# A change to a kernel

A Trainium2 kernel in raw Bass. Each change is traced through the code before it is run; then its result is given, and at the end why.

## The inputs

From the reference program:

~~~python
kernel_name = 'mk_flamingo_gated_d1_seqx_r4_0a0707'
~~~

The reference program's inputs, by name, type and shape:

~~~text
x: float32 [4, 1024, 256]
ctx_768: float32 [4, 154, 192]
mask_BxS2_bk0: bool [4, 154]
g_xattn: float32 [1]
g_ffn: float32 [1]
L0_xattn_W_q: float32 [256, 512]
L0_xattn_W_k: float32 [192, 512]
L0_xattn_W_v: float32 [192, 512]
L0_xattn_W_o: float32 [512, 256]
L0_xattn_b_o: float32 [256]
L0_ffn_gate_w: float32 [32, 256]
L0_ffn_e_bias: float32 [32]
L0_ffn_up_w: float32 [32, 128, 256]
L0_ffn_down_w: float32 [32, 256, 128]
L0_ffn_shared_up_w: float32 [512, 256]
L0_ffn_shared_down_w: float32 [256, 512]
~~~

## The kernel

This version passes the check below. Parts that the changes do not touch are left out, as marked.

~~~python
from contextlib import ExitStack
import concourse.bass as bass
from concourse import mybir
F32 = mybir.dt.float32
BF16 = mybir.dt.bfloat16
I32 = mybir.dt.int32
U32 = mybir.dt.uint32
U8 = mybir.dt.uint8
ALU = mybir.AluOpType
ACT = mybir.ActivationFunctionType
AX_X = mybir.AxisListType.X
P = 128
EPS = 1e-5
BIG = 3.0e38
MASKED = 2.0 ** 100
RSQRT_MAGIC = 1597463007.0
ROUTED_SCALE = 2.5
N_TOK, D = 4096, 256
NB, J = 4, 154
NH, DH, INNER = 8, 64, 512
KC, MC = D // P, INNER // P
NE, NG, GE, TOPG, TOPK = 32, 8, 4, 4, 6
NT = N_TOK // P
TB = 4
NBLK = NT // TB
JP = 160
NCH = NH * JP // P
BANK_H = (3, 2, 3)
BANK_0 = (0, 3, 5)
HALVES = ((0, 4), (1, 5), (2, 6), (3, 7))
REGION = N_TOK + P
N_TILES = 224
N_PAIRS = N_TILES // 2
DUMMY = NE * REGION
KEY_0, V_SIZE = 32, INNER + 2 * P
WIN = KEY_0 + P + DH
V_AT = NT * D
K_AT = V_AT + NB * V_SIZE
PROB_AT = K_AT + MC * NB * J
Q_AT = PROB_AT + NCH * P
ATT_AT = Q_AT + MC * P
TAIL = NE * 512
MAPS = ([("k", 0, m) for m in range(MC)] + [("v", 0, 0), ("v", 0, 1)] + [("k", 1, m) for m in range(MC)]
        + [("v", b, n) for b in range(1, NB) for n in range(2)])
MAP_BANKS = (0, 1, 2, 3, 6, 5, 3, 5, 6, 7, 3, 5, 5, 5, 5, 5)
HEAD_MAPS = 6
MAP_SLOT = {0: (6, 7, 8, 9), 1: (10, 11), 2: (12,), 3: (13,), 4: (14,), 5: (15,)}
HEADS_BANK = (7, 6)
CHUNKS = (1, 2, 3, 6, 7, 8, 0, 4, 5, 9)
LOWER_KEYS = ((0, 1, INNER), (1, 1, INNER + P), (2, 3, 2 * P), (1, 2, 3 * P), (0, 0, 0), (3, 4, P))
UPPER_KEYS = ((2, 2, 2 * P), (1, 1, 3 * P), (2, 3, INNER), (3, 3, INNER + P), (0, 0, 0), (3, 4, P))
C_EYE, C_IOTA, C_BASE, C_TRI, C_CUM, C_TILE, C_EXP, C_SEG, C_PAD, C_DST = 0, 128, 160, 192, 320, 448, 672, 673, 674, 675
C_UP = C_DST + TB * TOPK
WARM = 56
AHEAD, STORE_LAG = 8, 15
R_ID, R_W, R_TO, R_BASE, ROW = D, D + TOPK, D + 2 * TOPK, D + 3 * TOPK, D + 3 * TOPK + 2
GAP, FULL = 5, 3
DVE_NORM = tuple(t for t in range(10, NT) if t % 4 in (2, 3))
ACT_NORM = tuple(t for t in range(10, NT) if t % 4 in (0, 1))
ROW_0 = DUMMY - TOPK * N_TOK
EARLY, EARLY_PAIRS, XT_EARLY = 10, 14, 16
SEG_END = (EARLY, EARLY, 12, 16, 20, 24, 28, 30, 31, NT)
NSEG = len(SEG_END)
NTAB = -(-NSEG // 4)
C_ALL = C_UP + 4 * NTAB
TABLES = [(4 * a, min(4, NSEG - 4 * a) * NE) for a in range(NTAB)]
DONE = [-(-((TOPK * P * t + NE * (P - 1)) // P) // 2) for t in SEG_END[:-1]]
assert (TOPK * P * EARLY - NE * (P - 1)) // P >= 2 * EARLY_PAIRS
PART_READY = {0: DONE[1], EARLY: DONE[2], 12: DONE[3], 16: DONE[4], 20: DONE[5], 24: DONE[6]}
PART_LOAD = {DONE[1] + 5 + 11 * t // 5: t for t in range(24)}
PART_LOAD.update({DONE[6] + 5 + 2 * i: 24 + i for i in range(4)})
STORED = sum(p + STORE_LAG < N_PAIRS for p in PART_LOAD)
N_EARLY, N_LAST = len(PART_LOAD), NT - SEG_END[6]
LATE = [(i, s) for i in range(FULL, NBLK) for s in range(8) if i >= GAP or s >= 4][:-2 * TB]
SHARED_STEP = {10 + 11 * k // 3: task for k, task in enumerate(LATE)}
LAST = NBLK - 1
def flamingo_block(nc, x, x_t, ctx_t, mask, g_xattn, g_ffn, w_q, w_k, w_v, w_o, b_o, gate_t, e_bias,
                   w_sh, w_moe, consts, out):
    x_tiles = x.rearrange("(t p) d -> p t d", p=P)
    out_tiles = out.rearrange("(t p) d -> t p d", p=P)
    rows = nc.dram_tensor("routed_rows", [DUMMY + NE * P + P, ROW], F32, kind="Internal").ap()
    parts = nc.dram_tensor("token_parts", [TOPK * N_TOK + N_TILES * P, D], F32, kind="Internal").ap()
    part_tiles = parts[0:TOPK * N_TOK, :].rearrange("(t p k) d -> t p (k d)", p=P, k=TOPK)
    with ExitStack() as ctx:
        def sb(name, shape, dt):
            return ctx.enter_context(nc.sbuf_tensor(name, shape, dt))
        def sem(name):
            return ctx.enter_context(nc.semaphore(name))
        ps = ctx.enter_context(nc.psum_tensor("ps", [P, 8, 512], F32))
        x_all = sb("x_all", [P, NT, D], F32)
# ... lines 91 to 97 left out
        up_sh = w_shared[:, 0:1024].rearrange("p (c s n) -> p c s n", c=KC, s=4)
# ... lines 99 to 143 left out
        x2t = [a.rearrange("p (c n) -> p c n", c=KC) for a in (
            hid_0[:, 0:1024], hid_0[:, 1024:2048], mid[:, 0:1024], mid[:, 1024:2048], mid[:, 2048:3072],
            mid[:, 12 * ROW:12 * ROW + 1024], mid[:, 12 * ROW + 1024:12 * ROW + 2048], att[:, 2816:3840])]
        sums = big[:, 512:512 + N_LAST * TOPK * D].rearrange("p (r k d) -> p r k d", r=N_LAST, k=TOPK)
        parts_sb = [a.rearrange("p (k d) -> p k d", k=TOPK) for a in (
            big[:, TAIL:TAIL + TOPK * D], big[:, TAIL + TOPK * D:TAIL + 2 * TOPK * D],
            x_n2[:, :, :].rearrange("p t d -> p (t d)")[:, 0:TOPK * D])]
# ... lines 151 to 193 left out
        cum = sb("cum", [P, NTAB], F32)
        excl = sb("excl", [P, NTAB], F32)
        skip = sb("skip", [P, NTAB], F32)
        row_i = sb("row_i", [1, N_TILES], I32)
        exp_i = sb("exp_i", [1, N_TILES], I32)
        end_i = sb("end_i", [1, NE], I32)
        used = x_n1[:, 0, 0:N_TILES + 16]
        need_i = sb("need_i", [1, 8], I32)
        flat = hid[:, :, :, :].rearrange("p a s n -> p (a s n)")
        wk, wv, wq, wo = [flat[:, i * 1024:(i + 1) * 1024].rearrange("p (c n) -> p c n", c=n)
                          for i, n in enumerate((2, 2, KC, MC))]
        ctx_w = mid[:, 0:2 * NB * WIN].rearrange("p (c b w) -> p c b w", c=2, b=NB)
        s_x = [sem(f"x_loaded_{i}") for i in range(4)]
        s_xt = [sem(f"x_t_loaded_{i}") for i in range(4)]
# ... lines 208 to 249 left out
        s_relu = sem("shared_relu")
# ... lines 251 to 254 left out
        s_acc2 = sem("late_shared_added")
# ... lines 256 to 271 left out
        s_need = sem("used_pairs_counted")
# ... lines 273 to 276 left out
        s_xts = sem("rows_t")
        s_ewu = sem("expert_up_weights_copied")
        s_eht = sem("expert_hidden_t")
        s_ey = [sem(f"expert_out_by_{e}") for e in ("act", "dve")]
        s_pick = sem("row_weights_ready")
        s_ys = [sem(f"expert_out_scattered_{i}") for i in range(8)]
        s_pl = [sem(f"parts_loaded_{i}") for i in range(3)]
        s_pl2 = [sem(f"late_parts_loaded_{i}") for i in range(N_LAST)]
        s_fin = sem("tile_finished")
        s_st = sem("output_stored")
        norm_sets = [x_n2[:, 0:TB, :], x_n2[:, TB:2 * TB, :], x_n2b, x_n2c]
        def normed_blk(b):
            return norm_sets[b % 3 if b < NBLK - 1 else 3]
        def normed(t):
            return normed_blk(t // TB)[:, t % TB, :]
        def x2t_bank(b, j):
            return 5 if j == 0 else 4
        def down_bank(t):
            return 4 if t >= NT - TB and t % 2 else 5
        def up_bank(i, s):
            return 4 if i < LAST else s
        def ring_row(p):
            return ring[:, p % AHEAD, :, :] if p % AHEAD < 6 else ring_end[:, p % AHEAD - 6, :, :]
        def xt(p):
            return xt_early[p % 2] if p < XT_EARLY else xt_late[:, p % 2, :]
        block = ctx.enter_context(nc.Block())
        def saved(eng, g):
            return (g + 2) // 2 if eng == 0 else (g + 1) // 2
        @block.sync
        def _(sp):
            def load_x(i):
                sp.dma_start(x_all[:, 8 * i:8 * i + 8, :], x_tiles[:, 8 * i:8 * i + 8, :]).then_inc(s_x[i], 16)
            def load_x_t(i):
                sp.dma_start(xt_in[:, 8 * i:8 * i + 8, :, :], x_t[:, 8 * i:8 * i + 8, :, :]).then_inc(s_xt[i], 16)
            def load_ctx(b):
                for c in range(2):
                    sp.dma_start(ctx_w[:, c, b:b + 2, KEY_0:KEY_0 + J],
                                 ctx_t[:, c, b * J:(b + 2) * J].rearrange("p (b j) -> p b j", b=2)).then_inc(s_ctx[b // 2], 16)
# ... lines 315 to 336 left out
            def pad_ends(q):
                sp.load(regs[q % 4], end_i[0:1, 4 * q:4 * q + 4])
                for j in range(4):
                    at = sp.snap(regs[q % 4][j], min_val=0, max_val=DUMMY)
                    sp.dma_start(rows[bass.ds(at, P), :], pad_row[:]).then_inc(s_zf, 16)
# ... lines 342 to 347 left out
            def load_rows(p):
                if p % 2 == 0:
                    sp.load(regs[p // 2 % 4], row_i[0:1, 2 * p:2 * p + 4])
                if p >= AHEAD:
                    sp.wait_ge(s_rt, p - AHEAD + 1)
                    sp.wait_ge(s_pick, (p - AHEAD) // 2 + 1)
                for j in range(2):
                    at = sp.snap(regs[p // 2 % 4][p % 2 * 2 + j], min_val=0, max_val=DUMMY + NE * P)
                    sp.dma_start(ring_row(p)[:, j, :], rows[bass.ds(at, P), :]).then_inc(s_ld[p % AHEAD], 16)
            def store(t):
                sp.wait_ge(s_fin, t + 1)
                sp.dma_start(out_tiles[t], x_all[:, t, :]).then_inc(s_st, 16)
            for p in range(N_PAIRS):
                if p == 2048 // (2 * ROW):
                    pad_ends(6)
                    sp.wait_ge(s_up, 4 * 5)
                if p == 8:
                    pad_ends(5)
                if p == 11:
                    pad_ends(7)
                if p == EARLY_PAIRS:
                    for i in range(3):
                        sp.wait_ge(s_sca[i], 16 * 24 * len(range(i, NBLK, 3)))
                    sp.wait_ge(s_zf, 16 * (NE + 1))
                load_rows(p)
                if p - STORE_LAG in PART_LOAD:
                    store(PART_LOAD[p - STORE_LAG])
            sp.wait_ge(s_need, 1)
            need = [sp.value_load(need_i[0:1, j:j + 1], min_val=32 * (N_PAIRS - NE // 2) // 8, max_val=32 * N_PAIRS // 8)
                    for j in range(8)]
            for j in range(8):
                sp.wait_ge(s_ys[j], need[j])
            for i in range(N_LAST):
                sp.dma_start(sums[:, i, :, :].rearrange("p k d -> p (k d)"), part_tiles[NT - N_LAST + i]).then_inc(s_pl2[i], 16)
            for u in range(STORED, NT - N_LAST):
                store(u)
            sp.wait_ge(s_st, 16 * NT)
        @block.gpsimd
        def _(pool):
# ... lines 387 to 400 left out
            def add_bias(t):
                pool.wait_ge(s_var, t // 2 + 1)
                nc.gpsimd.tensor_tensor(x_all[:, t, :], x_all[:, t, :], bias_o[:], ALU.add).then_inc(s_xb, 1)
            for t in range(8):
                add_bias(t)
            def normalise(T):
                pool.wait_ge(s_rs, T + 1)
                p3 = prob[T % 3].rearrange("p (h j) -> p h j", h=NH)[:, :, 0:J]
                nc.gpsimd.tensor_tensor(p3, p3, rsum[:, T % 2, :].unsqueeze(2).broadcast_to([P, NH, J]),
                                        ALU.mult).then_inc(s_pn, 1)
            def scatter(i):
                t, k = i // TOPK, i % TOPK
                if t % TB == 0 and k == 0:
                    pool.wait_ge(s_slot, t // TB + 1)
                nc.gpsimd.indirect_dma_start(
                    rows, bass.IndirectOffsetOnAxis(ap=slots[:, t, k:k + 1], axis=0), normed(t), None
                ).then_inc(s_sca[t // TB % 3], 16)
# ... lines 418 to 440 left out
            def two_rows(i):
                scatter(i)
                scatter(i + 1)
            first = (NT + 2 - 11) * TOPK
            two_rows(first)
            pool.wait_ge(s_rk, NBLK - 1)
            two_rows(first + 2)
            pool.wait_ge(s_up, 4)
# ... lines 449 to 459 left out
            two_rows(first + 16)
            pool.wait_ge(s_x2p, NBLK)
            two_rows(first + 18)
            pool.wait_ge(s_lg, NBLK)
            two_rows(first + 20)
            pool.wait_ge(s_lt, NBLK)
            two_rows(first + 22)
            pool.wait_ge(s_up, 11)
# ... lines 468 to 471 left out
            two_rows(first + 28)
            pool.wait_ge(s_rk, NBLK)
            two_rows(first + 30)
            pool.wait_ge(s_dn, 4)
# ... lines 476 to 497 left out
            for p in range(N_PAIRS):
                pool.wait_ge(s_ey[p % 2], p // 2 + 1)
                for j in range(2):
                    nc.gpsimd.indirect_dma_start(
                        parts, bass.IndirectOffsetOnAxis(ap=place[:, p // 2 % 8, p % 2 * 2 + j:p % 2 * 2 + j + 1], axis=0),
                        y_sb[p % 8][:, j * D:(j + 1) * D], None,
                        bounds_check=bound, oob_is_err=False).then_inc(s_ys[p % 8], 16)
        @block.scalar
        def _(act):
            A = nc.scalar
# ... lines 508 to 514 left out
            def save_q(T):
                act.wait_ge(s_hq, T + 1)
                A.activation(q_t[T % 2].rearrange("p m n -> p (m n)"), ps[:, 4, :], ACT.Copy).then_inc(s_q, 1)
            def save_map(g):
                kind, b, n = MAPS[g]
                act.wait_ge(s_mp, g + 1)
                if kind == "k":
                    A.activation(k_all[:, n, 2 * b * J:2 * (b + 1) * J], ps[:, MAP_BANKS[g], 0:2 * J], ACT.Copy,
                                 scale=DH ** -0.5).then_inc(s_ma, 1)
                else:
                    w = 2 * P if n else INNER
                    A.activation(v_all[b][:, INNER * n:INNER * n + w], ps[:, MAP_BANKS[g], 0:w], ACT.Copy).then_inc(s_ma, 1)
# ... lines 527 to 535 left out
            def exps(T, q):
                if q < 2:
                    act.wait_ge(s_max, 2 * T + q + 1)
                if q == 0 and T >= 3:
                    act.wait_ge(s_ptp, 2 * T - 4)
                for i in range(BANK_H[q]):
                    h = BANK_0[q] + i
                    ins = A.activation(prob[T % 3][:, h * JP:h * JP + J], ps[:, q, i * J:(i + 1) * J], ACT.Exp,
                                       bias=nmax[:, T % 2, h:h + 1], scale=rstd1[:, T:T + 1], accum_out=esum[:, T % 2, h:h + 1])
                ins.then_inc(s_exp, 1)
            def normalise(T):
                act.wait_ge(s_rs, T + 1)
                for h in range(NH):
                    p1 = prob[T % 3][:, h * JP:h * JP + J]
                    ins = A.activation(p1, p1, ACT.Copy, scale=rsum[:, T % 2, h:h + 1])
                ins.then_inc(s_pna, 1)
            def save_prob_t(T, g):
                if g <= 1:
                    act.wait_ge(s_ptp, 2 * T + g + 1)
                if g == 0 and T >= 1:
                    act.wait_ge(s_hq, T + 4)
                n = 256 if g == 2 else 512
                A.activation(prob_t[:, 512 * g:512 * g + n], ps[:, (3, 6, 3)[g], 0:n], ACT.Copy).then_inc(s_pt, 1)
            def save_heads(T):
                act.wait_ge(s_hq, T + 5)
                A.activation(att_t.rearrange("p (a n) -> p a n", a=2), ps[:, HEADS_BANK[1]:HEADS_BANK[0] + 1, D:2 * D],
                             ACT.Copy).then_inc(s_at, 1)
            def hidden(i, s):
                act.wait_ge(s_up, 4 * i + s + 1)
                if s == 0 and i >= 2:
                    act.wait_ge(s_dn, 2 * (i - 1))
                h = h_shared[i][:, s, :]
                A.activation(h, ps[:, s, :], ACT.Relu).then_inc(s_relu, 1)
                act.drain()
                A.activation(h, h, ACT.Square).then_inc(s_h, 1)
            def hidden_late(i, s):
                act.wait_ge(s_up, 4 * i + s + 1)
                if s == 0:
                    act.wait_ge(s_dn2, 4 * (i - FULL))
                h = h_late[:, s, :]
                A.activation(h, ps[:, up_bank(i, s), :], ACT.Relu).then_inc(s_relu, 1)
                act.drain()
                A.activation(h, h, ACT.Square).then_inc(s_h, 1)
            def save_x2t(b, j):
                act.wait_ge(s_x2p, b + 1)
                if b == NBLK - 1:
                    act.wait_ge(s_av, NT)
                A.activation(x2t[b][:, :, 256 * j:256 * j + 256].rearrange("p c (t n) -> p c t n", t=2),
                             ps[:, x2t_bank(b, j), :].rearrange("p (t c n) -> p c t n", t=2, c=KC), ACT.Copy).then_inc(s_x2t, 1)
            def logits_exp(b):
                act.wait_ge(s_lg, b + 1)
                if b >= 1:
                    act.wait_ge(s_lt, b)
                A.activation(exp_t[:], ps[:, 5, 0:P], ACT.Exp, scale=-1.0).then_inc(s_le, 1)
# ... lines 590 to 633 left out
            def save_rows_t(p):
                act.wait_ge(s_rt, p + 1)
                if p == 0:
                    act.wait_ge(s_sca[2], 16 * 24 * 2)
                if p == XT_EARLY:
                    act.wait_ge(s_sca[1], 16 * 24 * 3)
                A.activation(xt(p), ps[:, p % 2, :], ACT.Copy).then_inc(s_xts, 1)
            regs = [[act.alloc_register(f"act_exp_{i}_{j}") for j in range(4)] for i in range(2)]
            def copy_up(p):
                if p == 0:
                    act.wait_ge(s_row, 1)
                    for i in range(3):
                        act.wait_ge(s_we[i], 16)
                if p % 2 == 0:
                    act.load(regs[p // 2 % 2], exp_i[0:1, 2 * p:2 * p + 4])
                for j in range(2):
                    e = act.snap(regs[p // 2 % 2][p % 2 * 2 + j], min_val=0, max_val=NE - 1)
                    ins = A.activation(w_up[p % 2][:, j, :], w_exp[:, bass.ds(e, 1), 0:256].rearrange("p a n -> p (a n)"), ACT.Copy)
                ins.then_inc(s_ewu, 1)
            def save_out(p):
                act.wait_ge(s_ed, p + 1)
                act.wait_ge(s_pick, p // 2 + 1)
                if p == 6:
                    act.wait_ge(s_sca[1], 16 * 24 * 2)
                if p >= 8:
                    act.wait_ge(s_ys[p % 8], 32 * (p // 8))
                for j in range(2):
                    ins = A.activation(y_sb[p % 8][:, j * D:(j + 1) * D], ps[:, 6, j * D:(j + 1) * D], ACT.Copy,
                                       scale=pair_w[:, p // 2 % 8, j, 0:1])
                ins.then_inc(s_ey[0], 1)
            def load_parts(t):
                if t in PART_READY:
                    for i in range(8):
                        act.wait_ge(s_ys[i], 32 * -(-(PART_READY[t] - i) // 8))
                if t == 0:
                    act.wait_ge(s_dn2, 4)
                if t >= 3:
                    act.wait_ge(s_fin, t - 2)
                for k in range(0, TOPK, 2):
                    act.dma_start(parts_sb[t % 3][:, k:k + 2, :].rearrange("p k d -> p (k d)"),
                                  part_tiles[t][:, k * D:(k + 2) * D]).then_inc(s_pl[t % 3], 16)
            for p in range(2):
                save_rows_t(p)
                copy_up(p)
            for p in range(N_PAIRS + 2):
                if p + 2 < N_PAIRS:
                    save_rows_t(p + 2)
                    copy_up(p + 2)
                if p >= 2 and p % 2 == 0:
                    save_out(p - 2)
                if p in SHARED_STEP and SHARED_STEP[p][1] < 4:
                    hidden_late(*SHARED_STEP[p])
                if p in PART_LOAD:
                    load_parts(PART_LOAD[p])
            for s in range(4):
                hidden_late(LAST, s)
            for t in range(NT - N_LAST, NT):
                act.wait_ge(s_fin, t + 1)
                act.dma_start(out_tiles[t], x_all[:, t, :]).then_inc(s_st, 16)
        @block.vector
        def _(dve):
            V = nc.vector
            def newton(var, y, a, half, tmp):
                V.tensor_scalar(a, var, EPS, None, ALU.add)
                V.tensor_scalar(half, var, EPS, -0.5, ALU.add, ALU.mult)
                dve.drain()
                V.tensor_scalar(tmp.bitcast(I32), a.bitcast(I32), 1, None, ALU.logical_shift_right)
                dve.drain()
                V.tensor_scalar(y.bitcast(I32), tmp.bitcast(I32), -1.0, RSQRT_MAGIC, ALU.mult, ALU.add)
# ... lines 703 to 710 left out
            def constants():
                dve.wait_ge(s_const, 16 * 6)
                dve.wait_ge(s_tanh, 1)
                dve.wait_ge(s_mrow, 16)
                V.tensor_scalar(mask_bf[:].rearrange("p b j -> p (b j)"), mask_u8, -1.0, MASKED / DH, ALU.add, ALU.mult).then_inc(s_mask, 1)
                V.tensor_copy(tri_bf[:], cst[:, C_TRI:C_TRI + P])
                V.tensor_scalar(bias_o[:], bias_o[:], tanh_g[:, 0:1], None, ALU.mult)
                dve.wait_ge(s_clr, 1)
                V.memset(pad_row[:, R_BASE:R_BASE + 1], 1.0).then_inc(s_ready, 1)
            def stats(t):
                dve.wait_ge(s_x[t // 8], 16)
                for i in range(2):
                    ins = V.bn_stats(st1[:, t % 4 + i, :], x_all[:, t + i, :])
                ins.then_inc(s_var, 1)
                dve.drain()
                for i in range(2):
                    V.bn_aggr(mv1[:, t + i, :], st1[:, t % 4 + i, :])
            def norm_in_scale(a, b):
                dve.drain()
                n = slice(a, b)
                newton(mv1[:, n, 1], rstd1[:, n], nwt[:, 0, n], nwt[:, 1, n], nwt[:, 2, n])
            def save_map(g):
                kind, b, n = MAPS[g]
                dve.wait_ge(s_mp, g + 1)
                if kind == "k":
                    V.tensor_scalar(k_all[:, n, 2 * b * J:2 * (b + 1) * J], ps[:, MAP_BANKS[g], 0:2 * J], DH ** -0.5, None,
                                    ALU.mult).then_inc(s_mv, 1)
                else:
                    w = 2 * P if n else INNER
                    V.tensor_copy(v_all[b][:, INNER * n:INNER * n + w], ps[:, MAP_BANKS[g], 0:w]).then_inc(s_mv, 1)
# ... lines 741 to 751 left out
            def maxima(T, q):
                if q == 0:
                    dve.wait_ge(s_sc, T + 1)
                h, n = BANK_0[q], BANK_H[q]
                V.tensor_reduce(nmax[:, T % 2, h:h + n], ps[:, q, 0:n * J].rearrange("p (a j) -> p a j", a=n),
                                op=ALU.max, axis=AX_X, negate=True)
            def scale_maxima(T, a, b):
                dve.drain()
                V.tensor_scalar(nmax[:, T % 2, a:b], nmax[:, T % 2, a:b], rstd1[:, T:T + 1], None, ALU.mult).then_inc(s_max, 1)
            def invert(T):
                dve.wait_ge(s_exp, 3 * T + 3)
                V.reciprocal(rsum[:, T % 2, :], esum[:, T % 2, :]).then_inc(s_rs, 1)
            def normalise(T):
                p3 = prob[T % 3].rearrange("p (h j) -> p h j", h=NH)[:, :, 0:J]
                V.tensor_tensor(p3, p3, rsum[:, T % 2, :].unsqueeze(2).broadcast_to([P, NH, J]), ALU.mult).then_inc(s_pnv, 1)
            def residual_add(T):
                dve.wait_ge(s_av, T + 1)
                dve.wait_ge(s_xb, T + 1)
                V.tensor_tensor(x_all[:, T, :], ps[:, 7, 0:D], x_all[:, T, :], ALU.add).then_inc(s_x1, 1)
            def residual_stats(T):
                dve.drain()
                V.bn_stats(st2[:], x_all[:, T, :])
                dve.drain()
                V.bn_aggr(mv2[:, T % (2 * TB), :], st2[:])
            def norm_out(b):
# ... lines 777 to 808 left out
                for _ in range(2):
# ... lines 810 to 814 left out
                    dve.drain()
                if 3 <= b < NBLK - 1:
                    dve.wait_ge(s_x2p, b - 2)
                    dve.wait_ge(s_sca[b % 3], 16 * 24 * (b // 3))
                for i in range(TB):
                    T = TB * b + i
                    V.tensor_scalar(normed(T)[:, 0:D], x_all[:, T, :], mv[:, i, 0:1], rstd2[:, i:i + 1],
                                    ALU.subtract, ALU.mult).then_inc(s_xn2, 1)
            def add_shared(i, h):
                dve.wait_ge(s_dn, 2 * i + h + 1)
                x2 = x_all[:, TB * i + 2 * h:TB * i + 2 * h + 2, :].rearrange("p t d -> p (t d)")
                V.scalar_tensor_tensor(x2, ps[:, 6 + h, :], tanh_g[:, 1:2], x2, ALU.mult, ALU.add).then_inc(s_acc, 1)
            def add_late(t, done=None):
                dve.wait_ge(s_dn2, t - TB * FULL + 1)
                V.scalar_tensor_tensor(x_all[:, t, :], ps[:, down_bank(t), t % 2 * D:(t % 2 + 1) * D], tanh_g[:, 1:2], x_all[:, t, :],
                                       ALU.mult, ALU.add).then_inc(done or s_acc2, 1)
            first, other, low, chosen = [grp[:, i, :, :] for i in range(4)]
            def router_scores(b):
                dve.wait_ge(s_lt, b + 1)
                V.tensor_scalar(score[:].rearrange("p t e -> p (t e)"), ps[:, 5, 0:P], 1.0, None, ALU.add)
                dve.drain()
                V.reciprocal(score[:], score[:])
                dve.drain()
                V.tensor_tensor(biased[:], score[:], bias_e[:].unsqueeze(1).broadcast_to([P, TB, NE]), ALU.add)
# ... lines 839 to 926 left out
            for T in range(NT + 3):
# ... lines 928 to 950 left out
                if T % 4 == 2 and T >= 6:
                    norm_out((T - 6) // 4)
                if T % 4 == 0 and T >= 8:
                    router_select((T - 8) // 4)
                if T < NT:
                    invert(T)
                for g in MAP_SLOT.get(T, ()):
                    if g % 2:
                        save_map(g)
                if T == 2:
                    norm_in_scale(4, 16)
                if T == 7:
                    norm_in_scale(16, NT)
                if T % 4 == 3 and T >= 7:
                    router_scores((T - 7) // 4)
            add_shared(0, 0)
            add_shared(0, 1)
            router_scores(7)
# ... lines 969 to 998 left out
            for a, (_, n) in enumerate(TABLES):
                V.scalar_tensor_tensor(inside[0:n, a, 0:N_TILES], cst[0:n, C_TILE:C_TILE + N_TILES], cum[0:n, a:a + 1],
                                       inside[0:n, a, 0:N_TILES], ALU.is_lt, ALU.mult).then_inc(s_pst, 1)
            dve.wait_ge(s_tab, 1)
            V.tensor_tensor(tile_key[:], tile_key[:], ps[:, 5, 0:N_TILES], ALU.add)
            V.tensor_copy(exp_i[:], ps[0:1, 5, 256:256 + N_TILES])
            dve.drain()
            V.tensor_scalar(row_i[:], tile_key[0:1, :], -1.0, None, ALU.add).then_inc(s_row, 1)
            V.tensor_scalar(used[0:1, 0:N_TILES], tile_key[0:1, :], DUMMY + 0.5, None, ALU.is_lt)
            V.tensor_scalar(used[0:1, N_TILES:N_TILES + 8], iota_e[0:1, 0:8], -2.0, 15.0, ALU.mult, ALU.add)
            dve.drain()
            V.tensor_reduce(used[0:1, N_TILES + 8:N_TILES + 9], used[0:1, 0:N_TILES], op=ALU.add, axis=AX_X)
            dve.drain()
            V.tensor_scalar(need_i[:], used[0:1, N_TILES:N_TILES + 8], used[0:1, N_TILES + 8:N_TILES + 9], None, ALU.add)
            dve.drain()
            V.tensor_scalar(need_i[:], need_i[:], 4, None, ALU.logical_shift_right)
            dve.drain()
            V.tensor_scalar(need_i[:], need_i[:], 32.0, None, ALU.mult).then_inc(s_need, 1)
            add_shared(2, 0)
            add_shared(2, 1)
            def pick_rows(q):
                for p in (2 * q, 2 * q + 1):
                    dve.wait_ge(s_ld[p % AHEAD], 32 * (p // AHEAD + 1))
                    if q >= 8:
                        dve.wait_ge(s_ys[p % 8], 32 * (p // 8 - 1))
                at = 2 * q % AHEAD
                r = (ring[:, at:at + 2, :, :] if at < 6 else ring_end).rearrange("p a j d -> p (a j) d")
# ... lines 1026 to 1035 left out
            def relu_square(p):
                dve.wait_ge(s_eu, p + 1)
                h, r = ps[:, 2 + p % 2, 0:256], relu[p % 2]
                V.tensor_scalar(r, h, 0.0, None, ALU.max)
                dve.drain()
                V.scalar_tensor_tensor(h_t[p % 3], h, 0.0, r, ALU.max, ALU.mult).then_inc(s_eht, 1)
            def save_out(p):
                dve.wait_ge(s_ed, p + 1)
                if p == 7:
                    dve.wait_ge(s_sca[2], 16 * 24 * 2)
                if p >= 8:
                    dve.wait_ge(s_ys[p % 8], 32 * (p // 8))
                w = pair_w[:, p // 2 % 8, 2:4, 0]
                V.tensor_tensor(y_sb[p % 8].rearrange("p (j d) -> p j d", j=2),
                                ps[:, 7, :].rearrange("p (j d) -> p j d", j=2),
                                w.unsqueeze(2).broadcast_to([P, 2, D]), ALU.mult).then_inc(s_ey[1], 1)
            def add_parts(t, step):
                g = parts_sb[t % 3]
                if step == 0:
                    dve.wait_ge(s_pl[t % 3], 48 * (t // 3 + 1))
                    V.tensor_tensor(g[:, 0:3, :], g[:, 0:3, :], g[:, 3:6, :], ALU.add)
                elif step == 1:
                    V.tensor_tensor(g[:, 0, :], g[:, 0, :], g[:, 1, :], ALU.add)
                    V.tensor_tensor(x_all[:, t, :], x_all[:, t, :], g[:, 2, :], ALU.add)
                else:
                    V.tensor_tensor(x_all[:, t, :], x_all[:, t, :], g[:, 0, :], ALU.add).then_inc(s_fin, 1)
            for p in range(N_PAIRS + 2):
                if p < N_PAIRS:
# ... lines 1064 to 1070 left out
                for step in (2, 1, 0):
                    if p - 3 - step in PART_LOAD:
                        add_parts(PART_LOAD[p - 3 - step], step)
                        dve.drain()
            for p, t in PART_LOAD.items():
                for step in range(3):
                    if p + 3 + step > N_PAIRS + 1:
                        add_parts(t, step)
                        dve.drain()
            for i in range(N_LAST):
                t = NT - N_LAST + i
                g = sums[:, i, :, :]
                dve.wait_ge(s_pl2[i], 16)
                V.tensor_tensor(g[:, 0:3, :], g[:, 0:3, :], g[:, 3:6, :], ALU.add)
                dve.drain()
                V.tensor_tensor(g[:, 0, :], g[:, 0, :], g[:, 1, :], ALU.add)
                V.tensor_tensor(x_all[:, t, :], x_all[:, t, :], g[:, 2, :], ALU.add)
                dve.drain()
                V.tensor_tensor(x_all[:, t, :], x_all[:, t, :], g[:, 0, :], ALU.add)
                dve.drain()
            for t in range(NT - N_LAST, NT):
                add_late(t, s_fin)
        @block.tensor
        def _(pe):
            M = nc.tensor.matmul
            pe.wait_ge(s_ones, 1)
            for i in range(WARM):
                M(ps[:, 4, 0:P], ones_bf[:], ones_bf[:], start=True, stop=True)
            pe.wait_ge(s_clr, 1)
            pe.wait_ge(s_wk, 16)
            def queries(T):
                if T % 8 == 0:
                    pe.wait_ge(s_xt[T // 8], 16)
                if T >= 1:
                    pe.wait_ge(s_q, T)
                if T >= 9 and T % TB == 1:
                    pe.wait_ge(s_x2t, 2 * ((T - 9) // TB) + 2)
                for m in range(MC):
                    for c in range(KC):
                        ins = M(ps[:, 4, m * P:(m + 1) * P], wq[:, c, m * P:(m + 1) * P], xt_in[:, T, c, :],
                                start=c == 0, stop=c == KC - 1, skip_group_check=True)
                return ins
            def two_heads(h, c):
                return wv[:, c, :].rearrange("p (g n) -> p g n", g=2)[:, :, h * DH:(h + 1) * DH]
            def map_half(b, bank, half, h, key, at, c):
                return M(ps[half * DH:(half + 1) * DH, bank, at:at + P], ctx_w[:, c, b, KEY_0 + key:KEY_0 + key + DH], two_heads(h, c),
                         start=c == 0, stop=c == 1, skip_group_check=True)
            def values_map(b, bank):
                for h, key, at in ((0, 0, 0), (3, KEY_0, P)):
                    for c in range(2):
                        M(ps[:, bank, at:at + P], ctx_w[:, c, b, KEY_0 + key:KEY_0 + key + P], two_heads(h, c), start=c == 0,
                          stop=c == 1, skip_group_check=True)
                for h, low, high, at in ((2, DH, 0, 2 * P), (1, KEY_0 + DH, KEY_0, 3 * P)):
                    for c in range(2):
                        map_half(b, bank, 0, h, low, at, c)
                        ins = map_half(b, bank, 1, h, high, at, c)
                return ins
            def ends_map(b, bank):
                for h, key, at in ((0, P, 0), (1, -KEY_0, P)):
                    for c in range(2):
                        map_half(b, bank, 0, h, key, at, c)
                        ins = map_half(b, bank, 1, h + 2, key, at, c)
                return ins
# ... lines 1134 to 1164 left out
            def bank_free(T, q):
                if T >= 1:
                    pe.wait_ge(s_exp, 3 * T - 2 + q)
            def mask_row(b, q):
                r = slice(0, DH) if q == 0 else slice(DH, 2 * DH)
                return M(ps[:, q, 0:BANK_H[q] * J].rearrange("p (h j) -> p h j", j=J), ones_bf[r, :],
                         mask_bf[r, b:b + 1, :].broadcast_to([DH, BANK_H[q], J]), start=True, stop=False,
                         skip_group_check=True)
            def head(T, m, half):
                b = T // (NT // NB)
                h = HALVES[m][half]
                q = 0 if h < BANK_0[1] else 1 if h < BANK_0[2] else 2
                r = slice(half * DH, (half + 1) * DH)
                at = (h - BANK_0[q]) * J
                return M(ps[:, q, at:at + J], q_t[T % 2][r, m, :], k_all[r, m, b * J:(b + 1) * J], start=False, stop=True,
                         skip_group_check=True)
# ... lines 1181 to 1214 left out
            def head_piece(T, q, rows, piece, start, stop=False):
                h, c, at = piece
                n, at = CHUNKS.index(5 * q + c) * P, at + q * DH
                return M(ps[h % 2 * DH:(h % 2 + 1) * DH, HEADS_BANK[q], D + h // 2 * P:D + (h // 2 + 1) * P],
                         v_all[T // (NT // NB)][rows, at:at + DH], prob_t[rows, n:n + P], start=start, stop=stop, skip_group_check=True)
            def heads_out(T):
# ... lines 1221 to 1224 left out
                for i in range(0, 6, 2):
                    head_piece(T, 0, lower, LOWER_KEYS[i], i == 0)
                    head_piece(T, 0, lower, LOWER_KEYS[i + 1], i == 0)
                    if i != 2:
                        pe.wait_ge(s_pt, 3 * T + (2 if i == 0 else 3))
                    head_piece(T, 1, upper, UPPER_KEYS[i], i == 0)
                    ins = head_piece(T, 1, upper, UPPER_KEYS[i + 1], i == 0)
# ... lines 1232 to 1239 left out
            def attn_out(T):
                pe.wait_ge(s_at, T + 1)
                if T == 0:
                    pe.wait_ge(s_wos, 1)
                for m in range(MC):
                    ins = M(ps[:, 7, 0:D], att_t[:, (m + 2) % MC * P:((m + 2) % MC + 1) * P], wo[:, m, :], start=m == 0, stop=m == MC - 1,
                            skip_group_check=True)
                ins.then_inc(s_av, 1)
            def normed_2_t(b, j):
# ... lines 1249 to 1253 left out
                for i in range(2):
                    T = TB * b + 2 * j + i
# ... lines 1256 to 1260 left out
            def logits(b):
                pe.wait_ge(s_x2t, 2 * b + 2)
                for c in range(KC):
                    for i in range(TB):
                        ins = M(ps[i * NE:(i + 1) * NE, 5, 0:P], gate_w[:, c, :], x2t[b][:, c, i * P:(i + 1) * P],
                                start=c == 0, stop=c == KC - 1, skip_group_check=True)
                ins.then_inc(s_lg, 1)
            def logits_t(b):
                pe.wait_ge(s_le, b + 1)
                nc.tensor.transpose(ps[:, 5, 0:P], exp_t[:], ident).then_inc(s_lt, 1)
            def ranks(b):
                pe.wait_ge(s_sel, b + 1)
                if b >= 1:
                    pe.wait_ge(s_slot, b)
                o = ps[:, 5, 0:P].rearrange("p (t e) -> p t e", t=TB)
                M(o, tri_bf[:], sel[:], start=True, stop=False, skip_group_check=True)
                M(o, ones_bf[:], live.unsqueeze(1).broadcast_to([P, TB, NE]), start=False, stop=False, skip_group_check=True)
                for i in range(TB - 1):
                    ins = M(o[:, i + 1:TB, :], ones_bf[:], sel[:, i:i + 1, :].broadcast_to([P, TB - 1 - i, NE]),
                            start=False, stop=i == TB - 2, skip_group_check=True)
                ins.then_inc(s_rk, 1)
            def up(i, s):
# ... lines 1283 to 1289 left out
                if i >= 1:
                    pe.wait_ge(s_relu, 4 * i + s - 3)
                for c in range(KC):
                    ins = M(ps[:, s, :], up_sh[:, c, s, :], x2t[i][:, c, :], start=c == 0, stop=c == KC - 1)
                ins.then_inc(s_up, 1)
            def down(i, h):
                if h == 0:
                    pe.wait_ge(s_h, 4 * i + 4)
                if i == 0:
                    pe.wait_ge((s_at, s_x1)[h], NT)
                else:
                    pe.wait_ge(s_acc, 2 * i - 1 + h)
                for t in (2 * h, 2 * h + 1):
                    for s in range(4):
                        ins = M(ps[:, 6 + h, t % 2 * D:(t % 2 + 1) * D], h_shared[i][:, s, t * P:(t + 1) * P], down_sh[:, s, :],
                                start=s == 0, stop=s == 3, skip_group_check=True)
                ins.then_inc(s_dn, 1)
            def up_late(i, s):
                if s == 0:
                    pe.wait_ge(s_x2t, 2 * i + 2)
                if i < LAST:
                    pe.wait_ge(s_relu, 4 * i + s)
                for c in range(KC):
                    ins = M(ps[:, up_bank(i, s), :], up_sh[:, c, s, :], x2t[i][:, c, :], start=c == 0, stop=c == KC - 1)
                ins.then_inc(s_up, 1)
            def down_late(t):
                if t % TB == 0:
                    pe.wait_ge(s_h, t + TB)
                if t > NT - TB + 1:
                    pe.wait_ge(s_fin, t - 1)
                elif TB * FULL < t <= NT - TB:
                    pe.wait_ge(s_acc2, t - TB * FULL)
                h = h_odd if t // TB == FULL else h_late
                for s in range(4):
                    ins = M(ps[:, down_bank(t), t % 2 * D:(t % 2 + 1) * D], h[:, s, t % TB * P:(t % TB + 1) * P], down_sh[:, s, :],
                            start=s == 0, stop=s == 3, skip_group_check=True)
                ins.then_inc(s_dn2, 1)
            for T in range(NT + 3):
                if T < NT:
                    scores(T)
                elif T == NT + 1:
                    for s in range(3):
                        up(0, s)
# ... lines 1333 to 1378 left out
            down(2, 0)
            pe.wait_ge(s_slot, NBLK)
            for a, (s, n) in enumerate(TABLES):
                for i in range(2):
# ... lines 1383 to 1413 left out
            def rows_t(p):
                pe.wait_ge(s_ld[p % AHEAD], 32 * (p // AHEAD + 1))
                if p == 0:
                    pe.wait_ge(s_relu, 4 * GAP)
                for j in range(2):
                    for c in range(KC):
                        ins = nc.tensor.transpose(ps[:, p % 2, j * 256 + c * P:j * 256 + (c + 1) * P],
                                                  ring_row(p)[:, j, c * P:(c + 1) * P], ident)
                return ins
            def expert(p, j):
                return pe.snap(regs[p // 2 % 2][p % 2 * 2 + j], min_val=0, max_val=NE - 1)
            def expert_up(p):
                pe.wait_ge(s_xts, p + 1)
                pe.wait_ge(s_ewu, p + 1)
                if p >= 2:
                    pe.wait_ge(s_eht, p - 1)
                for j in range(2):
                    for c in range(KC):
                        ins = M(ps[:, 2 + p % 2, j * P:(j + 1) * P], w_up[p % 2][:, j, c * P:(c + 1) * P],
                                xt(p)[:, j * 256 + c * P:j * 256 + (c + 1) * P],
                                start=c == 0, stop=c == KC - 1, skip_group_check=True)
                return ins
            def expert_down(p):
                if p % 2 == 0:
                    pe.load(regs[p // 2 % 2], exp_i[0:1, 2 * p:2 * p + 4])
                pe.wait_ge(s_eht, p + 1)
                if p < 2:
                    pe.wait_ge(s_acc, 2 * FULL - 1 + p)
                else:
                    pe.wait_ge(s_ey[p % 2], p // 2)
# ... lines 1444 to 1451 left out
            for p in range(N_PAIRS + 2):
                if p < N_PAIRS:
                    expert_up(p).then_inc(s_eu, 1)
                if p + 2 < N_PAIRS:
                    rows_t(p + 2).then_inc(s_rt, 1)
                if p >= 2:
                    expert_down(p - 2).then_inc(s_ed, 1)
                if p in SHARED_STEP:
                    i, s = SHARED_STEP[p]
                    if s < 4:
                        up_late(i, s)
                    else:
                        down_late(TB * i + s - 4)
            for s in range(4):
                if s in (0, 2):
                    pe.wait_ge((s_xts, s_eht)[s // 2], N_PAIRS)
                up_late(LAST, s)
            for t in range(NT - TB, NT):
                down_late(t)
_INS = ["x", "x_t", "ctx_t", "mask", "g_xattn", "g_ffn", "w_q", "w_k", "w_v", "w_o", "b_o", "gate_t", "e_bias",
        "w_sh", "w_moe", "consts"]
def kernel(x, ctx_768, mask_BxS2_bk0, g_xattn, g_ffn, L0_xattn_W_q, L0_xattn_W_k, L0_xattn_W_v, L0_xattn_W_o,
           L0_xattn_b_o, L0_ffn_gate_w, L0_ffn_e_bias, L0_ffn_up_w, L0_ffn_down_w, L0_ffn_shared_up_w,
# ... lines 1475 to 1481 left out
    def by_rows(a, chunks):
        a = np.asarray(a, f32)
        full = np.zeros((chunks * P, a.shape[1]), f32)
        full[:a.shape[0]] = a
        return full.reshape(chunks, P, -1).transpose(1, 0, 2)
    def by_halves(a):
        a = np.asarray(a, f32)
        return a.reshape(a.shape[0], NH, DH)[:, [h for pair in HALVES for h in pair], :].reshape(a.shape[0], -1)
# ... lines 1490 to 1524 left out
    for name in _INS:
        a = np.ascontiguousarray(arrays[name])
        feeds[f"in_{name}"] = a
        args.append(nc.dram_tensor(f"in_{name}", a.shape, mybir.dt.from_np(a.dtype), kind="ExternalInput").ap())
    out = nc.dram_tensor("out", arrays["x"].shape, F32, kind="ExternalOutput").ap()
# ... lines 1530 to 1533 left out
~~~

## The check

Each version is built for the chip and then run in the instruction-level simulator with its race detector on. The run must end, and the outputs must be finite and agree with the reference within bounds. A version can fail by a data race, a semaphore race, a deadlock, NaN or inf, wrong values, a read of memory that it has not written, or a refusal by the build. The simulator fills memory that was never written with NaN and refuses most reads of bytes that still belong to an earlier tile. The race detector takes semaphore waits and drains, with what follows from them, as order. Queue order serves between TensorE's matmuls and transposes, except in the row-tile case below; on another engine it does not order a compute instruction's write after an earlier compute instruction's read, whatever the distance. It also counts as data races, when nothing orders them, two engines on one PSUM bank and 32-partition quadrant, reads included; two matmuls from different row tiles of one tiling mode into one bank and quadrant; and two Pool instructions in which different Q7 cores both read or both write the same 16 partitions, the cores being counted from each operand's start partition. A wait on an engine's compute instruction covers its earlier compute instructions. Most reads of SBUF or PSUM bytes last written under another tensor's name are refused, padding included.

## Change 1, to the kernel above

~~~diff
--- before.py
+++ after.py
@@ -59,19 +59,19 @@
 ACT_NORM = tuple(t for t in range(10, NT) if t % 4 in (0, 1))
 ROW_0 = DUMMY - TOPK * N_TOK
 EARLY, EARLY_PAIRS, XT_EARLY = 10, 14, 16
-SEG_END = (EARLY, EARLY, 12, 16, 20, 24, 28, 30, 31, NT)
+SEG_END = (EARLY, EARLY, 12, 16, 20, 24, 26, 28, 30, NT)
 NSEG = len(SEG_END)
 NTAB = -(-NSEG // 4)
 C_ALL = C_UP + 4 * NTAB
 TABLES = [(4 * a, min(4, NSEG - 4 * a) * NE) for a in range(NTAB)]
 DONE = [-(-((TOPK * P * t + NE * (P - 1)) // P) // 2) for t in SEG_END[:-1]]
 assert (TOPK * P * EARLY - NE * (P - 1)) // P >= 2 * EARLY_PAIRS
-PART_READY = {0: DONE[1], EARLY: DONE[2], 12: DONE[3], 16: DONE[4], 20: DONE[5], 24: DONE[6]}
+PART_READY = {0: DONE[1], EARLY: DONE[2], 12: DONE[3], 16: DONE[4], 20: DONE[5]}
 PART_LOAD = {DONE[1] + 5 + 11 * t // 5: t for t in range(24)}
-PART_LOAD.update({DONE[6] + 5 + 2 * i: 24 + i for i in range(4)})
+PART_LOAD.update({103 + 2 * i: 24 + i for i in range(4)})
 STORED = sum(p + STORE_LAG < N_PAIRS for p in PART_LOAD)
-N_EARLY, N_LAST = len(PART_LOAD), NT - SEG_END[6]
-LATE = [(i, s) for i in range(FULL, NBLK) for s in range(8) if i >= GAP or s >= 4][:-2 * TB]
+N_LAST = NT - SEG_END[7]
+LATE = [(i, s) for i in range(FULL, NBLK) for s in range(8) if i >= GAP or s >= 4][:-TB]
 SHARED_STEP = {10 + 11 * k // 3: task for k, task in enumerate(LATE)}
 LAST = NBLK - 1
 def flamingo_block(nc, x, x_t, ctx_t, mask, g_xattn, g_ffn, w_q, w_k, w_v, w_o, b_o, gate_t, e_bias,
@@ -198,7 +198,7 @@
         exp_i = sb("exp_i", [1, N_TILES], I32)
         end_i = sb("end_i", [1, NE], I32)
         used = x_n1[:, 0, 0:N_TILES + 16]
-        need_i = sb("need_i", [1, 8], I32)
+        need_i = sb("need_i", [1, 16], I32)
         flat = hid[:, :, :, :].rearrange("p a s n -> p (a s n)")
         wk, wv, wq, wo = [flat[:, i * 1024:(i + 1) * 1024].rearrange("p (c n) -> p c n", c=n)
                           for i, n in enumerate((2, 2, KC, MC))]
@@ -292,9 +292,7 @@
         def x2t_bank(b, j):
             return 5 if j == 0 else 4
         def down_bank(t):
-            return 4 if t >= NT - TB and t % 2 else 5
-        def up_bank(i, s):
-            return 4 if i < LAST else s
+            return 5 if t < NT - TB else (0, 1, 4, 5)[t % 4]
         def ring_row(p):
             return ring[:, p % AHEAD, :, :] if p % AHEAD < 6 else ring_end[:, p % AHEAD - 6, :, :]
         def xt(p):
@@ -357,6 +355,16 @@
             def store(t):
                 sp.wait_ge(s_fin, t + 1)
                 sp.dma_start(out_tiles[t], x_all[:, t, :]).then_inc(s_st, 16)
+            def load_counts(which):
+                low, high = ((NT * TOPK, N_PAIRS), (SEG_END[7] * TOPK, DONE[7]))[which]
+                sp.wait_ge(s_need, 1)
+                return [sp.value_load(need_i[0:1, 8 * which + j:8 * which + j + 1], min_val=32 * ((low + 15 - 2 * j) // 16),
+                                      max_val=32 * ((2 * high + 15 - 2 * j) // 16)) for j in range(8)]
+            def load_parts(t):
+                sp.wait_ge(s_fin, t - 2)
+                for k in range(0, TOPK, 2):
+                    sp.dma_start(parts_sb[t % 3][:, k:k + 2, :].rearrange("p k d -> p (k d)"),
+                                 part_tiles[t][:, k * D:(k + 2) * D]).then_inc(s_pl[t % 3], 16)
             for p in range(N_PAIRS):
                 if p == 2048 // (2 * ROW):
                     pad_ends(6)
@@ -372,9 +380,12 @@
                 load_rows(p)
                 if p - STORE_LAG in PART_LOAD:
                     store(PART_LOAD[p - STORE_LAG])
-            sp.wait_ge(s_need, 1)
-            need = [sp.value_load(need_i[0:1, j:j + 1], min_val=32 * (N_PAIRS - NE // 2) // 8, max_val=32 * N_PAIRS // 8)
-                    for j in range(8)]
+            need = load_counts(1)
+            for j in range(8):
+                sp.wait_ge(s_ys[j], need[j])
+            for t in range(SEG_END[5], SEG_END[7]):
+                load_parts(t)
+            need = load_counts(0)
             for j in range(8):
                 sp.wait_ge(s_ys[j], need[j])
             for i in range(N_LAST):
@@ -573,7 +584,7 @@
                 if s == 0:
                     act.wait_ge(s_dn2, 4 * (i - FULL))
                 h = h_late[:, s, :]
-                A.activation(h, ps[:, up_bank(i, s), :], ACT.Relu).then_inc(s_relu, 1)
+                A.activation(h, ps[:, 4, :], ACT.Relu).then_inc(s_relu, 1)
                 act.drain()
                 A.activation(h, h, ACT.Square).then_inc(s_h, 1)
             def save_x2t(b, j):
@@ -683,10 +694,8 @@
                     save_out(p - 2)
                 if p in SHARED_STEP and SHARED_STEP[p][1] < 4:
                     hidden_late(*SHARED_STEP[p])
-                if p in PART_LOAD:
+                if p in PART_LOAD and PART_LOAD[p] < SEG_END[5]:
                     load_parts(PART_LOAD[p])
-            for s in range(4):
-                hidden_late(LAST, s)
             for t in range(NT - N_LAST, NT):
                 act.wait_ge(s_fin, t + 1)
                 act.dma_start(out_tiles[t], x_all[:, t, :]).then_inc(s_st, 16)
@@ -824,10 +833,10 @@
                 dve.wait_ge(s_dn, 2 * i + h + 1)
                 x2 = x_all[:, TB * i + 2 * h:TB * i + 2 * h + 2, :].rearrange("p t d -> p (t d)")
                 V.scalar_tensor_tensor(x2, ps[:, 6 + h, :], tanh_g[:, 1:2], x2, ALU.mult, ALU.add).then_inc(s_acc, 1)
-            def add_late(t, done=None):
+            def add_late(t):
                 dve.wait_ge(s_dn2, t - TB * FULL + 1)
                 V.scalar_tensor_tensor(x_all[:, t, :], ps[:, down_bank(t), t % 2 * D:(t % 2 + 1) * D], tanh_g[:, 1:2], x_all[:, t, :],
-                                       ALU.mult, ALU.add).then_inc(done or s_acc2, 1)
+                                       ALU.mult, ALU.add).then_inc(s_acc2, 1)
             first, other, low, chosen = [grp[:, i, :, :] for i in range(4)]
             def router_scores(b):
                 dve.wait_ge(s_lt, b + 1)
@@ -959,7 +968,7 @@
                         save_map(g)
                 if T == 2:
                     norm_in_scale(4, 16)
-                if T == 7:
+                if T == 11:
                     norm_in_scale(16, NT)
                 if T % 4 == 3 and T >= 7:
                     router_scores((T - 7) // 4)
@@ -1008,8 +1017,9 @@
             V.tensor_scalar(used[0:1, N_TILES:N_TILES + 8], iota_e[0:1, 0:8], -2.0, 15.0, ALU.mult, ALU.add)
             dve.drain()
             V.tensor_reduce(used[0:1, N_TILES + 8:N_TILES + 9], used[0:1, 0:N_TILES], op=ALU.add, axis=AX_X)
+            V.tensor_scalar(need_i[0:1, 8:16], used[0:1, N_TILES:N_TILES + 8], excl[0:1, 2:3], None, ALU.add)
             dve.drain()
-            V.tensor_scalar(need_i[:], used[0:1, N_TILES:N_TILES + 8], used[0:1, N_TILES + 8:N_TILES + 9], None, ALU.add)
+            V.tensor_scalar(need_i[0:1, 0:8], used[0:1, N_TILES:N_TILES + 8], used[0:1, N_TILES + 8:N_TILES + 9], None, ALU.add)
             dve.drain()
             V.tensor_scalar(need_i[:], need_i[:], 4, None, ALU.logical_shift_right)
             dve.drain()
@@ -1080,16 +1090,14 @@
             for i in range(N_LAST):
                 t = NT - N_LAST + i
                 g = sums[:, i, :, :]
+                add_late(t)
                 dve.wait_ge(s_pl2[i], 16)
                 V.tensor_tensor(g[:, 0:3, :], g[:, 0:3, :], g[:, 3:6, :], ALU.add)
                 dve.drain()
                 V.tensor_tensor(g[:, 0, :], g[:, 0, :], g[:, 1, :], ALU.add)
                 V.tensor_tensor(x_all[:, t, :], x_all[:, t, :], g[:, 2, :], ALU.add)
                 dve.drain()
-                V.tensor_tensor(x_all[:, t, :], x_all[:, t, :], g[:, 0, :], ALU.add)
-                dve.drain()
-            for t in range(NT - N_LAST, NT):
-                add_late(t, s_fin)
+                V.tensor_tensor(x_all[:, t, :], x_all[:, t, :], g[:, 0, :], ALU.add).then_inc(s_fin, 1)
         @block.tensor
         def _(pe):
             M = nc.tensor.matmul
@@ -1307,17 +1315,14 @@
             def up_late(i, s):
                 if s == 0:
                     pe.wait_ge(s_x2t, 2 * i + 2)
-                if i < LAST:
-                    pe.wait_ge(s_relu, 4 * i + s)
+                pe.wait_ge(s_relu, 4 * i + s)
                 for c in range(KC):
-                    ins = M(ps[:, up_bank(i, s), :], up_sh[:, c, s, :], x2t[i][:, c, :], start=c == 0, stop=c == KC - 1)
+                    ins = M(ps[:, 4, :], up_sh[:, c, s, :], x2t[i][:, c, :], start=c == 0, stop=c == KC - 1)
                 ins.then_inc(s_up, 1)
             def down_late(t):
                 if t % TB == 0:
                     pe.wait_ge(s_h, t + TB)
-                if t > NT - TB + 1:
-                    pe.wait_ge(s_fin, t - 1)
-                elif TB * FULL < t <= NT - TB:
+                if TB * FULL < t <= NT - TB:
                     pe.wait_ge(s_acc2, t - TB * FULL)
                 h = h_odd if t // TB == FULL else h_late
                 for s in range(4):
@@ -1462,10 +1467,7 @@
                         up_late(i, s)
                     else:
                         down_late(TB * i + s - 4)
-            for s in range(4):
-                if s in (0, 2):
-                    pe.wait_ge((s_xts, s_eht)[s // 2], N_PAIRS)
-                up_late(LAST, s)
+            pe.wait_ge(s_xts, N_PAIRS)
             for t in range(NT - TB, NT):
                 down_late(t)
 _INS = ["x", "x_t", "ctx_t", "mask", "g_xattn", "g_ffn", "w_q", "w_k", "w_v", "w_o", "b_o", "gate_t", "e_bias",
~~~

### Trace

1. The diff, in order.
   - SEG_END becomes (10, 10, 12, 16, 20, 24, 26, 28, 30, 32). PART_READY loses key 24. Tiles 24 to 27 sit at pairs 103 + 2i. N_LAST uses SEG_END[7], LATE is cut by TB, and N_EARLY goes.
   - need_i grows from 8 to 16 words.
   - down_bank gives banks 0, 1, 4, 5 to tiles 28 to 31, and up_bank goes.
   - SP gains load_counts and load_parts, and after its loop loads tiles 24 to 27 under s_ys, s_fin and s_pl.
   - ACT hidden_late reads bank 4. ACT loads only tiles below 24, and its trailing hidden_late calls go.
   - DVE: add_late always increments s_acc2, norm_in_scale(16, NT) moves from T = 7 to T = 11, need_i[8:16] is formed from excl[0:1, 2:3], and the tail loop calls add_late first and raises s_fin last.
   - PE: up_late uses bank 4 with its s_relu wait, down_late drops its s_fin wait, and the trailing up_late calls become a wait on s_xts.

2. Constants. (768t + 4064)/128 rounded down is 6t + 31, and half of that rounded up gives DONE = 3t + 16 = 46, 46, 52, 64, 76, 88, 94, 100, 106. NSEG is still 10, NTAB 3, N_LAST 4. PART_LOAD puts t = 0 at 51, t = 20 at 95, t = 23 at 101, then 103, 105, 107, 109, with no key repeated. PART_READY[20] = 88 covers tiles 20 to 23. STORED counts keys below 97: 21 tiles, 0 to 20. SP then stores 21 to 27 and ACT 28 to 31, so s_st reaches 16 * 32.

3. LATE had 32 tasks and now keeps 28, so block 7's four up tasks are k = 24 to 27, at p = 98, 101, 105, 109. down_late(27) is k = 23, p = 94. All keys lie inside the 114 trips.

4. Can block 7 in bank 4 overwrite unread data? up_late(7, 0) waits s_relu 28, which is hidden_late(6, 3), and up_late(7, s) waits 28 + s. Each write therefore follows the previous Relu read. hidden_late(7, 0) writes h_late after s_dn2 ≥ 16, that is after down_late(27). ACT and PE place the task at the same p, and PE's wait needs only the earlier task, so no cycle forms.

5. down_late for the last tiles. Tile 28 waits s_h ≥ 32, which covers Relu and Square of (7, 3) and frees bank 4. It also meets `TB * FULL < t <= NT - TB` and waits s_acc2 ≥ 16, the add of tile 27, which frees bank 5. Banks 0 and 1 were last read by save_rows_t(110) and (111), and `pe.wait_ge(s_xts, N_PAIRS)` covers both. Tiles 28, 29, 30, 31 go to banks 0, 1, 4, 5, so DVE reads one bank while PE fills another. The Trainium skill's PSUM page makes a collision a matter of bank and quadrant, and no pair shares one here. The removed s_fin waits protected shared banks that are now separate.

6. DVE tail. add_late(28) writes x_all[28]. A wait, the add on g and a drain follow before x_all[28] is read again, and another drain precedes the last add, which raises s_fin. The next iteration starts on another tile. Tiles 24 to 27 raise s_fin earlier, so the count is still t + 1 per tile.

7. Does tile 24 to 27 handling deadlock? DVE reaches add_parts(24, 0) at p = 106 and waits for SP. SP must first finish load_rows(111): s_rt ≥ 104 comes from rows_t(103) in PE's trip 101, and s_pick ≥ 52 covers pairs 102 and 103. The body of pick_rows and its call place are partly left out, but save_out(103) needs those weights before DVE reaches p = 106. SP's in-loop stores end with store(20), finished at DVE p = 100.

8. The count wait continues that chain. The bound is 100 pairs, so at most pair 99 is required; its output comes from trip 101 on DVE. load_parts(24) needs s_fin 22 (p = 102) and tile 25 needs 23. Tile 26 needs 24, raised by add_parts(23, 2) at p = 106, which precedes step 0 of tile 24 because steps run (2, 1, 0). Tile 27 needs 25, raised at p = 108, while its own step 0 falls at p = 112. Its step 2 would be p = 114 and runs in the follow-up loop. No cycle.

9. Two engines now increment s_pl. Could increments mix? SP's load 24 waits for tile 21 finished, 25 for 22, 26 for 23, 27 for 24. DVE had already waited the full 48 of each predecessor, and its last read of that parts_sb slot is done. Each wait is met by one load's increments only.

10. s_ys with dynamic values. save_out(p) waits `32 * (p // 8)` before refilling y_sb, so pair p + 8 is never scattered beside pair p on one semaphore. A threshold of 32m means the first m pairs of that slot have landed.

11. The count itself. Pairs p = 8m + j with first tile 16m + 2j < n number (n + 15 - 2j) // 16, which the code forms as (15 - 2j + n) >> 4, then times 32. For need_i[8:16], n = excl[0, 2]: table 2, first row, hence segment 8, expert 0. cum is compared with absolute tile numbers, so an exclusive companion there is the tiles of segments 0 to 7, tokens below tile 28. The bounds 168 and 200 fit low 28 * 6 and high 2 * DONE[7]. The lines that write excl are left out; its name and the printed use of cum support this reading.

12. need_i ordering: inputs in used precede a drain, columns 8 to 15 and 0 to 7 are both written before the drain ahead of the shift, and s_need comes on the last op. Both SP reads wait s_need. Growth is 32 bytes per partition, and SP takes eight more loaded values; nothing printed shows a register limit reached.

13. Do the sums at big[512:6656] overwrite live expert weights? They are loaded only after need(0), covering every used pair, as the preceding counts did; expert 0, at columns 0 to 511, stays intact.

14. norm_in_scale at T = 11: tiles 16 and up are first scaled well after that, and ACT's exps take rstd1 behind s_max. T = 11 has the same neighbours as T = 7, with router_scores following. Storage of mv1 and nwt is left out.

15. Segment ends 26 and 30 fall inside blocks; 10, 30 and 31 did too. router_slots and slot_step are partly left out, so no fault can be drawn there.

16. Forecast: no fault found. The riskiest new access is SP's early read of part tiles 24 to 27, closed by `sp.wait_ge(s_ys[j], need[j])` with counts from excl. The remaining doubt is the unseen meaning of excl and the segment code.

Verdict before the run: it passes the check (chance of passing: 83 in 100).

### Result

The version passed the check. It also gave the right result on a Trainium2 chip.

## Why change 1 passed

A near version deadlocked:

~~~text
DeadlockException: Deadlock detected!
simulate(): machine quiescent with 14 timeline(s) still parked — deadlock:
  Core 0: SP waits for DVE, DVE waits for PE, PE waits for SP.
  Core 0: SP is stuck at I-2198 (DMACopy, kernel.py:366): tile_finished (Sem210) is 23 and must be >= 24. DVE I-10399 (TensorTensor, kernel.py:1073) would add 1, but comes 18 instructions after I-10378, where DVE is stuck; 8 more instructions would add to it.
[cut]
~~~

From that version to this one:

~~~diff
--- before.py
+++ after.py
@@ -379,13 +379,11 @@
                     sp.wait_ge(s_zf, 16 * (NE + 1))
                 load_rows(p)
-                if p == 106:
-                    need = load_counts(1)
-                    for j in range(8):
-                        sp.wait_ge(s_ys[j], need[j])
-                    for t in range(SEG_END[5], SEG_END[5] + 3):
-                        load_parts(t)
                 if p - STORE_LAG in PART_LOAD:
                     store(PART_LOAD[p - STORE_LAG])
-            load_parts(SEG_END[5] + 3)
+            need = load_counts(1)
+            for j in range(8):
+                sp.wait_ge(s_ys[j], need[j])
+            for t in range(SEG_END[5], SEG_END[7]):
+                load_parts(t)
             need = load_counts(0)
             for j in range(8):
~~~

The easiest place to break is where SP puts its part loads among the row loads that feed the pipeline. `load_parts(t)` has `sp.wait_ge(s_fin, t - 2)`, so tile 26 needs 24 finished tiles. The 24th increment comes from `add_parts(23, 2)` in DVE trip 106, since tile 23's key is 101 and step 2 runs five trips later.

The near version ran the loads of tiles 24 to 26 right after `load_rows(106)`, ahead of `load_rows(107)`. PE's trip 105 calls `rows_t(107)`, which waits for that row load, and only afterwards reaches `expert_down(103)`. DVE likely stood in `save_out(103)`, short of trip 106. The message prints the cycle SP, DVE, PE, and `tile_finished` at 23 with 24 needed. That it is tile 26 follows from the code; the exact DVE and PE waits are likely.

Here `need = load_counts(1)` and `for t in range(SEG_END[5], SEG_END[7])` follow the whole loop. `load_rows(111)` needs only s_rt 104, raised in PE trip 101, and s_pick 52, so every row load goes out first. DVE's first need for the moved loads, `add_parts(24, 0)`, is in trip 106 and requires tile 24 alone. Step 2 of tile 23 precedes it in that trip. The rule comes from the code: an in-order issuer must not wait on progress that needs its own later DMA.

The trace in hindsight. Steps 7 and 8 decided it, by running the SP, PE and DVE trips around 106. Step 3 is false in one count: before the change LATE kept 24 tasks, since its list of 32 was cut by `[:-2 * TB]`; its 28 tasks now, and the trips drawn from them, are right. Steps 11, 13, 14 and 15 rested partly on left-out lines: what writes `excl`, which experts the unused pairs copy, where the statistics are placed, and the segment code. The pass shows that none of these fails the check with the test's inputs, and the chip's right result agrees. It does not prove the reading of `excl` for other routings. The doubt in step 12 about SP registers is settled, since the build accepted the kernel.

To carry over. When DMAs that wait on consumer progress move onto a queue that also feeds the pipeline, find which trip raises the awaited count, and check that every load that trip depends on was issued before the wait.
